# A change to a kernel

A Trainium2 kernel in raw Bass. Each change is traced through the code before it is run; then its result is given, and at the end why.

## The inputs

From the reference program:

~~~python
kernel_name = 'mk_xattn_ffn_d2_seqx_r4_0efcf5'
~~~

The reference program's inputs, by name, type and shape:

~~~text
x: float32 [4, 1024, 256]
ctx_512: float32 [4, 77, 128]
L0_xattn_Wq: float32 [256, 256]
L0_xattn_bq: float32 [256]
L0_xattn_Wk: float32 [128, 256]
L0_xattn_bk: float32 [256]
L0_xattn_Wv: float32 [128, 256]
L0_xattn_bv: float32 [256]
L0_xattn_Wo: float32 [256, 256]
L0_xattn_bo: float32 [256]
L0_ffn_wg: float32 [256, 8]
L0_ffn_w1: float32 [8, 256, 512]
L0_ffn_w3: float32 [8, 256, 512]
L0_ffn_w2: float32 [8, 512, 256]
L1_xattn_Wq: float32 [256, 256]
L1_xattn_Wkv: float32 [512, 128]
L1_xattn_Wo: float32 [256, 256]
L1_ffn_router_W: float32 [256, 15]
L1_ffn_router_b: float32 [15]
L1_ffn_sW1: float32 [256, 256]
L1_ffn_sb1: float32 [256]
L1_ffn_sW2: float32 [256, 256]
L1_ffn_sb2: float32 [256]
L1_ffn_eW1: float32 [15, 256, 256]
L1_ffn_eb1: float32 [15, 256]
L1_ffn_eW2: float32 [15, 256, 256]
L1_ffn_eb2: float32 [15, 256]
~~~

## The kernel

This version passes the check below. Parts that the changes do not touch are left out, as marked.

~~~python
from contextlib import ExitStack
from dataclasses import dataclass
from typing import Callable
import concourse.bass as bass
from concourse import mybir
ALU = mybir.AluOpType
ACT = mybir.ActivationFunctionType
F32 = mybir.dt.float32
F32R = mybir.dt.float32r
I32 = mybir.dt.int32
AX_X = mybir.AxisListType.X
P = 128
BATCH, SEQ, D = 4, 1024, 256
TOK = BATCH * SEQ
NT = TOK // P
GT = 4
GN = GT * P
NG = TOK // GN
GB = SEQ // GN
DC = D // P
KV, CTX = 77, 128
H, DH = 16, 16
HC = H // DC
EPS = 1e-5
E0, CAP, HID0 = 8, 1024, 512
E1, TOP, HID1 = 15, 3, 256
# ... lines 27 to 42 left out
    def inc(self, *event):
        assert self.events[self.n] == event, (self.events[self.n], event)
        self.n += 1
        return self.sem, self.by
# ... lines 47 to 60 left out
def build(nc, A, out):
# ... lines 62 to 65 left out
    def landing(name, events, after=None):
# ... lines 67 to 71 left out
    def matmul3(pe, o, w_hi, w_lo, x_hi, x_lo, first, last):
        pe.matmul(o, w_hi, x_hi, start=first, stop=False)
        pe.matmul(o, w_lo, x_hi, start=False, stop=False)
        return pe.matmul(o, w_hi, x_lo, start=False, stop=last)
    with ctx:
        bank = [ctx.enter_context(nc.psum_tensor(f"bank{i}", [P, BANK], F32)) for i in range(8)]
        x_sb = sb(ctx, "x_sb", [P, NT, D])
# ... lines 79 to 140 left out
        RING, VW = 17, DH + 1
# ... lines 142 to 145 left out
        a_bias = {k: landing("a_in_" + k, [()]) for k in ("bq", "bk", "bo", "bv")}
# ... lines 147 to 151 left out
        a_wo = signal("a_wo", grid(2, 2))
# ... lines 153 to 159 left out
        a_xT_p, a_xT_hi, a_xT_lo = (signal("a_xT_" + k, grid(2, NG, DC)) for k in ("p", "hi", "lo"))
        a_q_p, a_q_hi, a_q_lo = (signal("a_q_" + k, grid(2, NG, DC)) for k in ("p", "hi", "lo"))
# ... lines 162 to 165 left out
        a_max_p, a_nmax = signal("a_max_p", grid(2, NG, 4 * GT)), signal("a_nmax", grid(2, NG, 4 * GT))
        a_nmaxT_p, a_nmaxT = signal("a_nmaxT_p", grid(2, NG)), signal("a_nmaxT", grid(2, NG))
        a_s_p, a_prob = signal("a_s_p", grid(2, NG * NCK)), signal("a_prob", grid(2, NG * NCK))
        a_pv_p, a_recip, a_on = (signal("a_" + k, grid(2, NG, GT)) for k in ("pv_p", "recip", "on"))
        a_oT_p, a_oT_hi, a_oT_lo = (signal("a_oT_" + k, grid(2, NG, DC)) for k in ("p", "hi", "lo"))
        a_y_p, a_y, a_x = (signal("a_" + k, grid(2, NG, 2)) for k in ("y_p", "y", "x"))
        a_yb = signal("a_yb", grid(NG, 2))
        a_neg, a_shift = (signal("a_" + k, grid(range(3, NG))) for k in ("neg", "shift"))
        def attention(L, phase, wq_d, wk_d, wv_d, wo_d, biased):
            q_ln = 2 * L
            def routed(g):
                return L == 1 and g >= 0
            st = ExitStack()
            with st:
# ... lines 180 to 187 left out
                qb = sb(st, n + "qb", [P, 2 * DC])
                wq_hi, wq_lo = sb(st, n + "wq_hi", [P, DC, D], F32R), sb(st, n + "wq_lo", [P, DC, D], F32R)
                wo_hi, wo_lo = sb(st, n + "wo_hi", [P, DC, D], F32R), sb(st, n + "wo_lo", [P, DC, D], F32R)
                if biased:
                    bvb, bob = sb(st, n + "bvb", [P, D]), sb(st, n + "bob", [P, D])
# ... lines 193 to 195 left out
                xT_hi, xT_lo = sb(st, n + "xT_hi", [P, DC, GN], F32R), sb(st, n + "xT_lo", [P, DC, GN], F32R)
                q_hi, q_lo = sb(st, n + "q_hi", [P, DC, GN], F32R), sb(st, n + "q_lo", [P, DC, GN], F32R)
# ... lines 198 to 200 left out
                oT_hi, oT_lo = sb(st, n + "oT_hi", [P, DC, GN], F32R), sb(st, n + "oT_lo", [P, DC, GN], F32R)
                y_sb = [sb(st, n + f"y{i}", [P, 2, D]) for i in range(2)]
# ... lines 203 to 207 left out
            ctx_sb = late[0:KV, 6 * D:6 * D + BATCH * CTX].rearrange("p (b c) -> p b c", b=BATCH)
            ctxT = late[:, 8 * D:8 * D + BATCH * 2 * KV].rearrange("p (b i s) -> p b i s", b=BATCH, i=2)
            ctxl = late[:, 11 * D:11 * D + BATCH * P].rearrange("p (b s) -> p b s", b=BATCH)
            k_lo = oT_lo[:].rearrange("p c n -> p (c n)")[:, 0:DC * BATCH * KV].rearrange("p (c n) -> p c n", c=DC)
# ... lines 212 to 221 stand in the diff
                    m.then_inc(*a_xT_p.inc(L, g, c))
# ... lines 223 to 231 stand in the diff
                    m_, j, half = i // (2 * GT), i // 2 % GT, i % 2
                    b = g // GB
                    if i == 0:
                        e.wait_ge(*(a_kblk(L, b, DC - 1) if b else a_kblk0(L, DC - 1)))
                    e.wait_ge(*a_q_lo(L, g, m_))
                    if i >= 2:
                        e.wait_ge(*a_nmax(L, g, i - 2))
                    elif g >= 3:
                        e.wait_ge(*a_oT_lo(L, g - 3, i))
                    elif g > 0:
                        e.wait_ge(*a_nmax(L, g - 1, 4 * GT - 2 + i))
                    hs = slice(half * HC // 2, (half + 1) * HC // 2)
                    e.matmul(bank[2 + i % 2][:, 0:HC // 2 * KV], q_hi[:, m_, j * P:(j + 1) * P],
                             kblk[b % 2][:, m_, hs, :].rearrange("p h s -> p (h s)"), start=True,
# ... lines 246 to 251 stand in the diff
                def score(g, s):
                    k, b = g * NCK + s, g // GB
# ... lines 254 to 259 left out
                    if k == 0:
                        e.wait_ge(*a_kaug_one(L, BATCH - 1))
# ... lines 262 to 284 left out
                def values(g, i):
                    j, half, r = i // NCK, i % NCK // 5, i % 5
                    w, b, ts = bank[6 + j % 2], g // GB, slice(j * P, (j + 1) * P)
                    if i % NCK == 0:
# ... lines 289 to 295 stand in the diff
                            e.wait_ge(*a_vp(L, BATCH - 1, 4))
                    o = w[:, half * 8 * VW:(half + 1) * 8 * VW]
                    x = prob[:, (g * NCK + half * 5 + r) % RING, ts]
                    if r < 4:
                        wide = 4 if r == 0 else 1
                        e.matmul(o[:, 2 * VW * r:2 * VW * (r + wide)], x,
# ... lines 302 to 309 left out
                def out_turn(g, c):
                    e.wait_ge(*a_on(L, g, GT - 1))
                    if g + 2 < NG:
                        e.wait_ge(*a_nmax(L, g + 2, 4 * GT - 2 + c))
                    elif g > 0:
                        e.wait_ge(*a_oT_lo(L, g - 1, c))
# ... lines 316 to 331 stand in the diff
                for b in range(BATCH):
                    m = e.transpose(bank[2][:, b * KV:(b + 1) * KV], ctx_sb[:, b, :], ident[0:KV, 0:KV])
# ... lines 334 to 336 left out
                for m_ in range(DC):
                    e.matmul(bank[4 + m_][:, 0:BATCH * KV].rearrange("p (b s) -> p b s", b=BATCH),
# ... lines 339 to 346 left out
                top_turn(0)
                for c in range(DC):
                    turn(1, c)
                for m_ in range(DC):
                    query(1, m_)
                for g in range(NG + 1):
                    for i in range(4 * GT):
                        if i % 3 == 0 and g < NG:
                            score(g, i // 3)
                        if g + 1 < NG:
                            top(g + 1, i)
                        if g > 0:
                            for k in range(i * NCK * GT // (4 * GT), (i + 1) * NCK * GT // (4 * GT)):
# ... lines 360 to 400 stand in the diff
                    e.wait_ge(*a_shift(g))
                    e.wait_ge(*a_xT_p(L, g - 1, DC - 1))
                    for j in js:
                        e.activation(xn[:, j, :], x_sb[:, g * GT + j, :], ACT.Identity, bias=shift[:, g % 2, j:j + 1],
                                     scale=ln[2][:, g % 2, 1, j:j + 1]).then_inc(*ln_out[q_ln].inc(g, j))
                def turned(g, c):
                    e.wait_ge(*a_xT_p(L, g, c))
                    if g > 0:
                        e.wait_ge(*a_q_p(L, g - 1, DC - 1))
                    e.activation(xT_hi[:, c, :], bank[c][:, :], ACT.Copy).then_inc(*a_xT_hi.inc(L, g, c))
                def query(g, m_):
                    e.wait_ge(*a_q_p(L, g, m_))
                    if g == 0 and biased:
                        e.wait_ge(*a_bias["bq"]())
# ... lines 415 to 421 stand in the diff
                    r = slice(0, P if s % 5 < 4 else WIDTH[3])
                    e.wait_ge(*a_s_p(L, k))
                    if k == NCK:
                        e.wait_ge(*a_v_p(L, BATCH - 1))
                        e.wait_ge(*a_wo(L, 1))
# ... lines 427 to 431 left out
                def out_turned(g, c):
                    e.wait_ge(*a_oT_p(L, g, c))
                    if g > 0:
                        e.wait_ge(*a_y_p(L, g - 1, 1))
                    e.activation(oT_hi[:, c, :], bank[2 + c][:, :], ACT.Copy).then_inc(*a_oT_hi.inc(L, g, c))
                def back(g, half):
# ... lines 438 to 444 stand in the diff
                e.activation(ctxT[:, :, :, :], ctxT_p.broadcast_to([P, BATCH, 2, KV]), ACT.Copy).then_inc(
                    *a_ctxT.inc(L, 0))
                e.wait_ge(*a_blank(L, "ctxl"))
                e.activation(ctxl.rearrange("p b (j s) -> p b j s", j=4)[:, :, :, 0:REST],
                             ctxT_p[:, :, :, KV - REST:].broadcast_to([P, BATCH, 4, REST]), ACT.Copy).then_inc(
                    *a_ctxT.inc(L, 1))
                e.wait_ge(*a_in["wq"](L))
                e.activation(wq_hi[:], stage_q, ACT.Copy).then_inc(*a_wq_hi.inc(L))
                if biased:
                    e.wait_ge(*a_bias["bk"]())
                else:
                    e.wait_ge(*a_nobias("qb"))
                for m_ in range(DC):
                    e.wait_ge(*a_k_p(L, m_))
                    e.activation(k_hi[:, m_, :], bank[4 + m_][:, 0:BATCH * KV], ACT.Identity,
                                 bias=qb[:, DC + m_:DC + m_ + 1]).then_inc(*a_k_hi.inc(L, m_))
                if L == 0:
                    e.wait_ge(*const("half"))
                def one_hot(b):
                    e.activation(kaug[96:96 + H, :, b, :, :],
                                 ident[96:96 + H, 96:96 + H].rearrange("p (r i o) -> p r i o", i=2, o=1).broadcast_to(
                                     [H, NPAIR, 2, KV]), ACT.Copy).then_inc(*a_kaug_one.inc(L, b))
# ... lines 467 to 489 left out
                for c in range(DC):
                    turned(1, c)
                for m_ in range(DC):
                    query(1, m_)
                for g in range(NG + 1):
# ... lines 495 to 522 stand in the diff
                    e.wait_ge(*a_xT_hi(L, g, c))
                    e.tensor_tensor(xT_lo[:, c, :], bank[c][:, :], f(xT_hi[:, c, :]), ALU.subtract).then_inc(
# ... lines 525 to 531 stand in the diff
                    m_, j, half = i // (2 * GT), i // 2 % GT, i % 2
                    h0 = m_ * HC + half * HC // 2
# ... lines 534 to 536 left out
                    e.tensor_reduce(nmax[:, j, h0:h0 + HC // 2],
                                    bank[2 + i % 2][:, 0:HC // 2 * KV].rearrange("p (h s) -> p h s", s=KV), AX_X,
                                    ALU.max, negate=True).then_inc(*a_nmax.inc(L, g, i))
                def top_turned(g):
# ... lines 541 to 544 left out
                    e.tensor_copy(nmaxT[:, :], bank[0][0:H, :]).then_inc(*a_nmaxT.inc(L, g))
                def make_values(b):
                    e.wait_ge(*a_v_p(L, b))
                    if b == 0 and biased:
                        e.wait_ge(*a_bias["bv"]())
# ... lines 550 to 557 left out
                def normalise(g, j):
# ... lines 559 to 563 left out
                    else:
                        e.wait_ge(*a_vp(L, BATCH - 1, 4))
# ... lines 566 to 575 left out
                def norm(g, part):
                    if part == 0:
                        e.wait_ge(*x_io[g]("load" if L == 0 else "reload"))
                        if g >= 3:
                            e.wait_ge(*ln_out[q_ln](g - 2, GT - 1))
                    ln_sums(e, q_ln, g, ln, range(2 * part, 2 * part + 2))
                    if part == 1:
                        ln_variance(e, q_ln, g, ln)
                        if L == 1 and g >= 3:
                            e.tensor_scalar(neg[:, g % 2, :], ln[1][:, g % 2, :, 0], -1.0, None, ALU.mult).then_inc(
                                *a_neg.inc(g))
# ... lines 587 to 599 left out
                else:
                    e.wait_ge(*a_nobias("qb"))
# ... lines 602 to 616 left out
                if biased:
                    e.wait_ge(*a_bias["bq"]())
# ... lines 619 to 627 left out
                for m_ in range(DC):
                    query(1, m_)
                for g in range(NG + 1):
                    for i in range(4 * GT):
                        if g + 1 < NG:
                            top(g + 1, i)
                        if g > 0 and i % 4 == 0 and i > 0:
# ... lines 635 to 671 stand in the diff
                    ln_root(e, q_ln, g, ln)
                    if g > 0:
                        e.wait_ge(*a_xT_p(L, g - 1, DC - 1))
                    ln_apply(e, q_ln, g, ln, xn, range(GT))
                def scaled(g):
                    ln_root(e, q_ln, g, ln)
                    e.wait_ge(*ln_rstd(q_ln, g))
                    e.wait_ge(*a_neg(g))
                    e.tensor_tensor(shift[:, g % 2, :], neg[:, g % 2, :], ln[2][:, g % 2, 1, :], ALU.mult).then_inc(
                        *a_shift.inc(g))
                def key_block(b):
                    if b == 1:
                        e.wait_ge(*a_k_hi(L, DC - 1))
                    else:
                        e.wait_ge(*a_max_p(L, (b - 1) * GB - 1, 4 * GT - 1))
# ... lines 687 to 765 left out
                e.tensor_copy(vl[:, :, :, :, 1, DH], rest[:].rearrange("p (b c r) -> p b c r", b=1, c=1).broadcast_to(
                    [P, BATCH, DC, 4])).then_inc(*a_blank.inc(L, "one_l"))
                e.wait_ge(*a_blank(L, "one_l"))
                e.wait_ge(*a_kaug_hi2(L))
                e.wait_ge(*a_kaug_one(L, BATCH - 1))
# ... lines 771 to 774 left out
                normed(2)
                key_block(1)
                e.wait_ge(*a_in["wo"](L))
                e.tensor_copy(wo_hi[:], stage_o).then_inc(*a_wo.inc(L, 0))
                e.wait_ge(*a_wo(L, 0))
                e.tensor_tensor(wo_lo[:], stage_o, f(wo_hi[:]), ALU.subtract).then_inc(*a_wo.inc(L, 1))
                for b in range(BATCH):
# ... lines 782 to 812 stand in the diff
                    after(e, phase)
            def sp(e):
                def load_x(g):
                    ts = slice(g * GT, (g + 1) * GT)
                    if L == 0:
                        e.dma_start(x_sb[:, ts, :], x_in[:, ts, :]).then_inc(*x_io[g].inc("load"))
                    else:
                        e.dma_start(x_sb[:, ts, :], rows(acc_d)[:, ts, :]).then_inc(*x_io[g].inc("reload"))
                def augment(g, m_):
                    u = (g * DC + m_) % 3
                    e.wait_ge(*a_q_lo(L, g, m_))
# ... lines 824 to 830 left out
                def augment_max(g):
                    e.wait_ge(*a_nmaxT(L, g))
# ... lines 833 to 844 left out
                if biased:
                    e.dma_start(qb[:, 0:DC], A["L0_xattn_bq"]).then_inc(*a_bias["bq"].inc())
# ... lines 847 to 892 left out
        def expert_choice(phase, score, slot, stage, wts):
            st = ExitStack()
            with st:
# ... lines 896 to 900 left out
                lg, pr = sb(st, n + "lg", [P, NT, E0]), sb(st, n + "pr", [P, NT, E0])
# ... lines 902 to 912 left out
            logits = bank[7]
# ... lines 914 to 916 left out
            def pe(e):
                def turn(g):
                    e.wait_ge(*ln_out[1](g, GT - 1))
                    for c in range(DC):
                        i = 2 * g + c
                        if i >= 3:
                            e.wait_ge(*g_xT((i - 3) // 2, (i - 3) % 2))
                        for j in range(GT):
                            m = e.transpose(bank[i % 3][:, j * P:(j + 1) * P],
                                            xn[:, g * GT + j, c * P:(c + 1) * P], ident[:, :])
                        m.then_inc(*g_xT_p.inc(g, c))
# ... lines 928 to 978 left out
            def dve(e):
                def norm(g, part):
                    if part == 0:
                        ln_sums(e, 1, g, ln, range(GT))
                        ln_variance(e, 1, g, ln)
                    else:
                        ln_apply(e, 1, g, ln, xn[:, g * GT:(g + 1) * GT, :], range(GT))
# ... lines 986 to 1048 left out
                e.tensor_tensor_scan(rank[:], gt[:], zeros[:], 0.0, ALU.add, ALU.add).then_inc(*g_sel.inc("place"))
# ... lines 1050 to 1079 left out
            def sp(e):
# ... lines 1081 to 1083 left out
                for g in range(NG):
                    ts = slice(g * GT, (g + 1) * GT)
# ... lines 1086 to 1121 left out
        def experts_swiglu(phase, st, score, slot, stage, wts):
# ... lines 1123 to 1168 left out
                def turn(i, c):
                    if i > 0:
                        e.wait_ge(*s_xT_lo(i - 1, c))
                    e.wait_ge(*s_xs(i, GT - 1))
                    for j in range(GT):
                        m = e.transpose(bank[c][:, j * P:(j + 1) * P], xs[:, j, c * P:(c + 1) * P], ident[:, :])
                    m.then_inc(*s_xT_p.inc(i, c))
# ... lines 1176 to 1222 left out
            def act(e):
# ... lines 1224 to 1228 left out
                def scaled(i):
                    x, half = divmod(i, NBE)
                    e.wait_ge(*s_gather[i % 3](i, GT - 1))
                    e.wait_ge(*s_list(x, "weight"))
                    if i > 0:
                        e.wait_ge(*s_xT_p(i - 1, DC - 1))
                    for j in range(GT):
                        at = half * GT + j
                        e.activation(xs[:, j, :], xg[i % 3][:, j, :], ACT.Copy, scale=weight[:, x, at:at + 1]).then_inc(
                            *s_xs.inc(i, j))
                def turned(i, c):
                    e.wait_ge(*s_xT_p(i, c))
                    if i >= 2:
                        e.wait_ge(*s_h_p(i - 2, HCH - 1, 1))
                    e.activation(xT[i % 2][0][:, c, :], bank[c][:, :], ACT.Copy).then_inc(*s_xT_hi.inc(i, c))
# ... lines 1244 to 1281 left out
            def dve(e):
# ... lines 1283 to 1329 left out
                def turned(i, c):
                    e.wait_ge(*s_xT_hi(i, c))
                    e.tensor_tensor(xT[i % 2][1][:, c, :], bank[c][:, :], f(xT[i % 2][0][:, c, :]),
                                    ALU.subtract).then_inc(*s_xT_lo.inc(i, c))
# ... lines 1334 to 1453 left out
        r_xT_p, r_x32, r_logit_p = (signal("r_" + k, grid(NG, 2)) for k in ("xT_p", "x32", "logit_p"))
        r_exp, r_tail = signal("r_exp", grid(NG)), signal("r_tail", grid(NG))
        r_top = signal("r_top", [(g,) + k for g in range(NG) for k in
                                 [("logit",), ("max",), ("diff",), ("sum",), ("recip",)]
                                 + [(k, j) for j in range(GT) for k in ("top8", "index")]
                                 + [("number",), ("weight",), ("chosen",), ("sel",)] + [("count", j) for j in range(GT)]
                                 + [("carry",)] * (g + 1 < NG) + [("place",), ("slots",), ("slot_f",), ("slot",)]])
# ... lines 1461 to 1466 left out
            "expert_min", "expert_int", "pick")])
        class Route:
# ... lines 1469 to 1474 stand in the diff
                self.stats, self.mv = sb(st, n + "stats", [P, GT, 6]), sb(st, n + "mv", [P, GT, 2])
                self.var, self.neg = sb(st, n + "var", [P, GT]), sb(st, n + "neg", [P, GT])
                self.rw, self.rb = sb(st, n + "rw", [P, DC, E1]), sb(st, n + "rb", [P, E1])
# ... lines 1478 to 1480 left out
                self.pr, self.sel, self.place = (sb(st, n + k, [P, GT, E1]) for k in ("pr", "sel", "place"))
                self.chosen = sb(st, n + "chosen", [P, GT, TOP, E1])
# ... lines 1483 to 1492 stand in the diff
                                        self.rec[g % XR][:, 2 * half + o, c * P:(c + 1) * P], ident[:, :])
                m.then_inc(*r_xT_p.inc(g, half))
            def pe_logits(self, e, g, half):
# ... lines 1496 to 1505 stand in the diff
                e.wait_ge(*r_top(g, "count", GT - 2))
                if g == 0:
# ... lines 1508 to 1514 stand in the diff
                    *r_rank_p.inc(g))
            def act_apply(self, e, g):
# ... lines 1517 to 1519 left out
                for j in range(GT):
                    t = g * GT + j
                    e.activation(self.rec[g % XR][:, j, 0:D], x_sb[:, t, :], ACT.Identity, bias=self.shift[:, t:t + 1],
                                 scale=self.rstd[:, t:t + 1]).then_inc(*ln_out[3].inc(g, j))
            def act_turned(self, e, g, half):
# ... lines 1525 to 1531 stand in the diff
                e.activation(self.pr[:], self.pr[:], ACT.Exp).then_inc(*r_exp.inc(g))
            def act_behind(self, e, g):
                e.wait_ge(*r_top(g, "weight"))
                e.wait_ge(*r_shift(g, 0))
                e.activation(self.rec[g % XR][:, :, D:REC], self.tail[:, g % 2, :, :, :].rearrange("p t a k -> p t (a k)"),
                             ACT.Copy).then_inc(*r_tail.inc(g))
            def dve_sums(self, e, g, part):
                if part == 0:
                    e.wait_ge(*a_x(1, g, 1))
                    if g > 0:
                        e.wait_ge(*r_shift(g - 1, 1))
                if part < 2:
                    for j in (2 * part, 2 * part + 1):
                        e.bn_stats(self.stats[:, j, :], x_sb[:, g * GT + j, :]).then_inc(*r_stats.inc(g, j))
# ... lines 1546 to 1552 left out
            def over_e(self, a):
                return a.rearrange("p (t o) -> p t o", o=1).broadcast_to([P, GT, E1])
            def dve_logit(self, e, g):
                pr, red = self.pr, self.red
# ... lines 1557 to 1563 stand in the diff
                e.tensor_reduce(red[:, 0, :], pr[:], AX_X, ALU.max).then_inc(*r_top.inc(g, "max"))
                e.wait_ge(*r_top(g, "max"))
                e.tensor_tensor(pr[:], pr[:], self.over_e(red[:, 0, :]), ALU.subtract).then_inc(*r_top.inc(g, "diff"))
            def dve_sum(self, e, g):
                e.wait_ge(*r_exp(g))
                e.tensor_reduce(self.red[:, 1, :], self.pr[:], AX_X, ALU.add).then_inc(*r_top.inc(g, "sum"))
                e.wait_ge(*r_top(g, "sum"))
                e.reciprocal(self.red[:, 2, :], self.red[:, 1, :]).then_inc(*r_top.inc(g, "recip"))
            def dve_top(self, e, g, js):
                for j in js:
                    e.max(self.gates8[:, j, :], self.pr[:, j, :]).then_inc(*r_top.inc(g, "top8", j))
                    e.wait_ge(*r_top(g, "top8", j))
                    e.max_index(self.index[:, j, :], self.gates8[:, j, :], self.pr[:, j, :]).then_inc(
                        *r_top.inc(g, "index", j))
            def dve_number(self, e, g):
# ... lines 1579 to 1593 left out
            def dve_count(self, e, g):
# ... lines 1595 to 1604 left out
                if g + 1 < NG:
                    e.wait_ge(*r_top(g, "count", GT - 1))
                    if g > 0:
                        e.wait_ge(*r_rank_p(g - 1))
# ... lines 1609 to 1615 stand in the diff
                                self.place[:].rearrange("p t (o e) -> p t o e", o=1).broadcast_to([P, GT, TOP, E1]),
                                ALU.mult).then_inc(*r_top.inc(g, "slots"))
# ... lines 1618 to 1635 left out
            def pool_root(self, e, g):
                ts = slice(g * GT, (g + 1) * GT)
# ... lines 1638 to 1642 left out
                e.tensor_tensor(self.rstd[:, ts], self.var[:], neg_half[:, :], ALU.pow).then_inc(*r_rstd.inc(g))
                e.wait_ge(*r_rstd(g))
                e.tensor_tensor(self.shift[:, ts], self.neg[:], self.rstd[:, ts], ALU.mult).then_inc(*r_shift.inc(g, 1))
            def pool_send(self, e, g, js):
                e.wait_ge(*r_top(g, "slot"))
                e.wait_ge(*r_tail(g))
                for j in js:
                    for k in range(TOP):
                        e.indirect_dma_start(
                            out=slots_d, out_offset=bass.IndirectOffsetOnAxis(ap=self.slot_i[:, g % 2, j, k:k + 1], axis=0),
                            in_=self.rec[g % XR][:, j, :], in_offset=None).then_inc(*r_sent[g % XR].inc(g, j, k))
# ... lines 1654 to 1659 left out
        def router(phase, keep, room, braw, blo, row_expert, row_n, blank, per, per_i, end_i):
            bias, pick, sw_hi, sw_lo, rstd, shift, expert_f, expert_i, row_i, w_hi, w_lo = keep
            past = room[:].rearrange("p c n -> p (c n)")[:, 0:NBLK * E1].rearrange("p (b e) -> p b e", e=E1)
            blocks, blkf = room[:, 3, 120:120 + NBLK], room[:, 3, 240:240 + 2 * NBLK].rearrange("p (k b) -> p k b", k=2)
            LAST = (NG - 2, NG - 1)
            def pe(e):
# ... lines 1666 to 1672 stand in the diff
                e.wait_ge(*r_top(NG - 1, "place"))
                e.matmul(bank[7][:, 64:64 + E1], route.all1[:, 0:1].broadcast_to([P, P]),
                         route.count[:, (NG - 1) % 2, GT, :], start=True, stop=True).then_inc(*r_total_p.inc())
# ... lines 1676 to 1691 left out
            def dve(e):
                for part in range(3):
                    route.dve_sums(e, NG - 1, part)
                e.memset(f(bias[:]), 0.0).then_inc(*r_bias.inc("blank"))
                for g in LAST:
# ... lines 1697 to 1702 left out
                    if g + 1 < NG:
                        e.wait_ge(*r_bias("blank"))
                        e.wait_ge(*r_braw(1, 3))
                        e.tensor_copy(bias[0:2 * NE, :, :], braw[:]).then_inc(*r_bias.inc("hi"))
# ... lines 1707 to 1809 left out
        class Shared:
# ... lines 1811 to 1813 left out
            def turn(self, e, g):
                e.wait_ge(*f_xn(g))
                for c in range(DC):
                    e.wait_ge(*(f_x_lo(g - 1, c) if g else b_xT_lo(NU - 1)))
                    for j in range(GT):
                        m = e.transpose(bank[c][:, j * P:(j + 1) * P], self.xn[:, j, c * P:(c + 1) * P], ident[:, :])
                    m.then_inc(*f_xT_p.inc(g, c))
            def hidden(self, e, g):
                x_hi, x_lo = self.x[g % 2]
                for m_ in range(N2):
                    ws, w = slice(m_ * P, (m_ + 1) * P), bank[2 + m_][:, :]
# ... lines 1825 to 1831 left out
            def apply(self, e, g):
                if g:
                    e.wait_ge(*f_xT_p(g - 1, DC - 1))
                for j in range(GT):
                    t = g * GT + j
                    m = e.activation(self.xn[:, j, :], x_sb[:, t, :], ACT.Identity, bias=self.shift[:, t:t + 1],
                                     scale=self.rstd[:, t:t + 1])
                m.then_inc(*f_xn.inc(g))
            def turned(self, e, g):
                for c in range(DC):
                    e.wait_ge(*f_xT_p(g, c))
                    e.activation(self.x[g % 2][0][c], bank[c][:, :], ACT.Copy).then_inc(*f_x_hi.inc(g, c))
# ... lines 1844 to 1870 left out
        def experts_relu(keep, xg, xT, h32, hT, y_sb, own, place, ids, xn):
            bias, pick, sw_hi, sw_lo, rstd, shift, expert_f, expert_i, row_i, w_hi, w_lo = keep
# ... lines 1873 to 1876 left out
            def pe(e):
                expert = {}
                def turn(w, src):
                    for c in range(2):
                        for j in range(CB):
                            m = e.transpose(w[:, (c * CB + j) * P:(c * CB + j + 1) * P], src[:, j, c * P:(c + 1) * P],
                                            ident[:, :])
                    return m
# ... lines 1885 to 2070 left out
                def add(g, k, to, what):
                    e.tensor_tensor(to, what, to, ALU.add).then_inc(*f_sum.inc(g, k))
# ... lines 2073 to 2198 left out
~~~

## The check

Each version is built for the chip and then run in the instruction-level simulator with its race detector on. The run must end, and the outputs must be finite and agree with the reference within bounds. A version can fail by a data race, a semaphore race, a deadlock, NaN or inf, wrong values, a read of memory that it has not written, or a refusal by the build. The simulator fills memory that was never written with NaN and refuses most reads of bytes that still belong to an earlier tile.

## Change 1, to the kernel above

~~~diff
--- before.py
+++ after.py
@@ -212,10 +212,12 @@
             vt = on
             def pe(e):
                 def turn(g, c):
-                    if g > 0 and c == 0:
-                        e.wait_ge(*a_nmaxT(L, g - 1))
-                    elif g > 0:
-                        e.wait_ge(*a_q_lo(L, g - 1, 1))
+                    if g == 1 and c == 0:
+                        e.wait_ge(*a_nmaxT(L, 0))
+                    if g > 0:
+                        e.wait_ge(*a_q_lo(L, g - 1, 1 - c))
+                    if g >= 4 and c == 1:
+                        e.wait_ge(*a_y(L, g - 4, 1))
                     e.wait_ge(*(ln_out[q_ln](g, GT - 1) if g else ln_first(q_ln, GT - 1)))
                     for j in range(GT):
                         m = e.transpose(bank[c][:, j * P:(j + 1) * P], xn[:, j, c * P:(c + 1) * P], ident[:, :])
@@ -223,9 +225,11 @@
                 def query(g, m_):
                     e.wait_ge(*a_xT_lo(L, g, DC - 1))
                     e.wait_ge(*a_wq_lo(L))
+                    if m_ == 1 and g > 1:
+                        e.wait_ge(*a_nmaxT(L, g - 1))
                     ws = slice(m_ * P, (m_ + 1) * P)
                     for c in range(DC):
-                        m = matmul3(e, bank[m_][:, :], wq_hi[:, c, ws], wq_lo[:, c, ws], xT_hi[:, c, :],
+                        m = matmul3(e, bank[1 - m_][:, :], wq_hi[:, c, ws], wq_lo[:, c, ws], xT_hi[:, c, :],
                                     xT_lo[:, c, :], c == 0, c == DC - 1)
                     m.then_inc(*a_q_p.inc(L, g, m_))
                 def top(g, i):
@@ -246,6 +250,8 @@
                              stop=True).then_inc(*a_max_p.inc(L, g, i))
                 def top_turn(g):
                     e.wait_ge(*a_nmax(L, g, 4 * GT - 1))
+                    if 0 < g < NG - 1:
+                        e.wait_ge(*a_xT_lo(L, g + 1, 0))
                     for j in range(GT):
                         m = e.transpose(bank[0][0:H, j * P:(j + 1) * P], nmax[:, j, :], ident[:, :])
                     m.then_inc(*a_nmaxT_p.inc(L, g))
@@ -289,7 +295,7 @@
                         if j >= 2:
                             e.wait_ge(*a_on(L, g, j - 2))
                         elif g > 0:
-                            e.wait_ge(*a_y(L, g - 1, j))
+                            e.wait_ge(*a_on(L, g - 1, j + 2))
                     if i == 0:
                         e.wait_ge(*a_prob(L, g * NCK + NCK - 1))
                         if g == 0:
@@ -316,16 +322,22 @@
                     for j in range(GT):
                         m = e.transpose(bank[2 + c][:, j * P:(j + 1) * P], on[:, j, c * P:(c + 1) * P], ident[:, :])
                     m.then_inc(*a_oT_p.inc(L, g, c))
-                def back(g, half):
-                    w = bank[6 + half]
-                    e.wait_ge(*a_oT_lo(L, g, DC - 1))
-                    e.wait_ge(*a_wo(L, 1))
-                    for o in range(2):
-                        ts = slice((2 * half + o) * P, (2 * half + o + 1) * P)
-                        for c in range(DC):
-                            m = matmul3(e, w[:, o * D:(o + 1) * D], oT_hi[:, c, ts], oT_lo[:, c, ts], wo_hi[:, c, :],
-                                        wo_lo[:, c, :], c == 0, c == DC - 1)
-                    m.then_inc(*a_y_p.inc(L, g, half))
+                def back(g, k):
+                    half, o, c, t = k // 12, k // 6 % 2, k // 3 % 2, k % 3
+                    if k == 0:
+                        e.wait_ge(*a_oT_lo(L, g, DC - 1))
+                        e.wait_ge(*a_wo(L, 1))
+                        if g + 3 < NG:
+                            e.wait_ge(*a_q_lo(L, g + 3, 0))
+                        if g > 0:
+                            e.wait_ge(*a_y(L, g - 1, 1))
+                    elif k == 12:
+                        e.wait_ge(*a_y(L, g, 0))
+                    ts = slice((2 * half + o) * P, (2 * half + o + 1) * P)
+                    m = e.matmul(bank[1][:, o * D:(o + 1) * D], (oT_lo if t == 1 else oT_hi)[:, c, ts],
+                                 (wo_lo if t == 2 else wo_hi)[:, c, :], start=(k % 6 == 0), stop=(k % 6 == 5))
+                    if k % 12 == 11:
+                        m.then_inc(*a_y_p.inc(L, g, half))
                 if L == 0:
                     e.wait_ge(*const("half"))
                 e.wait_ge(*a_in["ctx"](L))
@@ -360,41 +372,42 @@
                                 values(g - 1, k)
                         elif i % 4 == 3:
                             make_values(i // 4)
-                        if routed(g - 3) and i in (2, 3):
-                            if i == 3 and g + 1 < NG:
-                                e.wait_ge(*a_q_lo(L, g + 1, 1))
-                            route.pe_turn(e, g - 3, i - 2)
-                        elif routed(g - 3) and i in (5, 8):
-                            route.pe_logits(e, g - 3, i // 8)
-                    if g + 1 < NG:
+                        if g > 1 and i in (0, 1, 2, 4, 5, 6):
+                            at = (0, 4, 8, 8, 12, 16, 20)[i]
+                            for k in range(at, at + 4):
+                                back(g - 2, k)
                         if routed(g - 3):
-                            e.wait_ge(*r_top(g - 3, "logit"))
-                        top_turn(g + 1)
+                            if i == 2:
+                                e.wait_ge(*(a_q_lo(L, g + 1, 1) if g + 1 < NG else a_nmaxT(L, NG - 1)))
+                                route.pe_turn(e, g - 3, 0)
+                            elif i == 4:
+                                route.pe_logits(e, g - 3, 0)
+                                route.pe_turn(e, g - 3, 1)
+                            elif i == 6:
+                                route.pe_logits(e, g - 3, 1)
+                        if g + 2 < NG and i in (8, 9):
+                            turn(g + 2, i - 8)
                     if g < NG:
                         score(g, 6)
                     if g + 2 < NG:
-                        for c in range(DC):
-                            turn(g + 2, c)
+                        query(g + 2, 0)
+                    if g + 1 < NG:
+                        top_turn(g + 1)
                     if g < NG:
                         score(g, 7)
                     if g > 0:
                         for c in range(DC):
                             out_turn(g - 1, c)
                     if routed(g - 3):
-                        e.wait_ge(*a_on(L, g - 1, 2))
                         route.pe_ranks(e, g - 3)
                     if g < NG:
                         score(g, 8)
                     if g + 2 < NG:
-                        for m_ in range(DC):
-                            query(g + 2, m_)
+                        query(g + 2, 1)
                     if g < NG:
                         score(g, 9)
-                    if g > 0:
-                        if routed(g - 3):
-                            e.wait_ge(*r_top(g - 3, "place"))
-                        for half in range(2):
-                            back(g - 1, half)
+                for k in range(24):
+                    back(NG - 1, k)
                 end_of(e, phase)
             def act(e):
                 def apply(g, js):
@@ -415,7 +428,7 @@
                     if g > 0:
                         e.wait_ge(*a_qaug[((g - 1) * DC + m_) % 3](L, g - 1, m_, 11))
                         e.wait_ge(*a_max_p(L, g - 1, 4 * GT - 1))
-                    e.activation(q_hi[:, m_, :], bank[m_][:, :], ACT.Identity, bias=qb[:, m_:m_ + 1]).then_inc(
+                    e.activation(q_hi[:, m_, :], bank[1 - m_][:, :], ACT.Identity, bias=qb[:, m_:m_ + 1]).then_inc(
                         *a_q_hi.inc(L, g, m_))
                 def exp(g, s):
                     k = g * NCK + s
@@ -438,7 +451,7 @@
                     e.wait_ge(*a_y_p(L, g, half))
                     if g > 0:
                         e.wait_ge(*a_x(L, g - 1, half))
-                    e.activation(y_sb[half][:].rearrange("p j d -> p (j d)"), bank[6 + half][:, :], ACT.Copy).then_inc(
+                    e.activation(y_sb[half][:].rearrange("p j d -> p (j d)"), bank[1][:, :], ACT.Copy).then_inc(
                         *a_y.inc(L, g, half))
                 ctxT_p = bank[2][:, 0:BATCH * KV].rearrange("p (b i s) -> p b i s", b=BATCH, i=1)
                 e.wait_ge(*a_ctxT_p(L))
@@ -495,28 +508,34 @@
                     for s in range(NCK):
                         if g < NG:
                             exp(g, s)
-                        if routed(g - 3) and s in (1, 2):
-                            route.act_turned(e, g - 3, s - 1)
-                        if L == 1 and s in (3, 4) and 3 <= g + 2 < NG:
-                            apply(g + 2, range(2 * s - 6, 2 * s - 4))
-                        if routed(g - 3) and s == 3:
-                            route.act_exponent(e, g - 3)
-                        if routed(g - 3) and s == 5:
+                        if s == 0 and g > 1:
+                            back(g - 2, 0)
+                        if s in (0, 1) and routed(g - 3):
+                            if s == 1 and 3 <= g + 2 < NG:
+                                apply(g + 2, (0, 1))
+                            route.act_turned(e, g - 3, s)
+                        elif s == 1 and L == 1 and 3 <= g + 2 < NG:
+                            apply(g + 2, (0, 1))
+                        if s == 2:
+                            if g > 1:
+                                back(g - 2, 1)
+                            if L == 1 and 3 <= g + 2 < NG:
+                                apply(g + 2, (2, 3))
+                            if routed(g - 3):
+                                route.act_exponent(e, g - 3)
+                        if s in (2, 3) and g + 2 < NG:
+                            turned(g + 2, s - 2)
+                        if s == 5 and routed(g - 3):
                             route.act_behind(e, g - 3)
-                        if s == 6 and g + 2 < NG:
-                            for c in range(DC):
-                                turned(g + 2, c)
+                        if s in (6, 8) and g + 2 < NG:
+                            query(g + 2, s // 8)
                         if s == 7 and g > 0:
                             for c in range(DC):
                                 out_turned(g - 1, c)
-                        if s == 8 and g + 2 < NG:
-                            for m_ in range(DC):
-                                query(g + 2, m_)
-                        if s == 9 and g > 0:
-                            for half in range(2):
-                                back(g - 1, half)
                     if routed(g - 2):
                         route.act_apply(e, g - 2)
+                for half in range(2):
+                    back(NG - 1, half)
                 end_of(e, phase)
             def dve(e):
                 def turned(g, c):
@@ -525,7 +544,7 @@
                         *a_xT_lo.inc(L, g, c))
                 def query(g, m_):
                     e.wait_ge(*a_q_hi(L, g, m_))
-                    e.scalar_tensor_tensor(out=q_lo[:, m_, :], in0=bank[m_][:, :], scalar=qb[:, m_:m_ + 1],
+                    e.scalar_tensor_tensor(out=q_lo[:, m_, :], in0=bank[1 - m_][:, :], scalar=qb[:, m_:m_ + 1],
                                            in1=f(q_hi[:, m_, :]), op0=ALU.add, op1=ALU.subtract).then_inc(
                         *a_q_lo.inc(L, g, m_))
                 def top(g, i):
@@ -635,37 +654,41 @@
                             normalise(g - 1, i // 4 - 1)
                         elif g == 0 and i % 4 == 3:
                             make_values(i // 4)
-                        if routed(g - 2) and i in (1, 2, 3):
-                            route.dve_sums(e, g - 2, i - 1)
+                        if g + 3 < NG and i in (1, 2):
+                            norm(g + 3, i - 1)
                         if routed(g - 3):
-                            if i == 9:
+                            if i == 7:
                                 route.dve_logit(e, g - 3)
-                            elif i == 10:
+                            elif i == 9:
                                 route.dve_sum(e, g - 3)
-                            elif i in (11, 13):
-                                route.dve_top(e, g - 3, (0, 1) if i == 11 else (2, 3))
+                                route.dve_top(e, g - 3, (0,))
+                            elif i in (10, 11):
+                                route.dve_top(e, g - 3, (i - 9,))
+                            elif i == 13:
+                                route.dve_top(e, g - 3, (3,))
+                                route.dve_number(e, g - 3)
                             elif i == 14:
-                                route.dve_number(e, g - 3)
-                            elif i == 15:
                                 route.dve_count(e, g - 3)
+                        if g + 2 < NG and i in (10, 11):
+                            turned(g + 2, i - 10)
                     if g > 0:
                         normalise(g - 1, GT - 1)
+                    if routed(g - 2):
+                        route.dve_sums(e, g - 2, 0)
+                        route.dve_sums(e, g - 2, 1)
                     if g + 1 < NG:
                         top_turned(g + 1)
-                    if g + 3 < NG:
-                        for part in range(2):
-                            norm(g + 3, part)
                     if g + 2 < NG:
-                        for c in range(DC):
-                            turned(g + 2, c)
+                        query(g + 2, 0)
+                    if routed(g - 2):
+                        route.dve_sums(e, g - 2, 2)
                     if g > 0:
                         for c in range(DC):
                             out_turned(g - 1, c)
+                    if g + 2 < NG:
+                        query(g + 2, 1)
                     if routed(g - 3):
                         route.dve_place(e, g - 3)
-                    if g + 2 < NG:
-                        for m_ in range(DC):
-                            query(g + 2, m_)
                 end_of(e, phase)
             def pool(e):
                 def normed(g):
@@ -782,31 +805,35 @@
                     make_values(b)
                 if L == 1:
                     route.pool_consts(e)
+                def add(g):
+                    for half in range(2):
+                        xt = x_sb[:, g * GT + 2 * half:g * GT + 2 * half + 2, :]
+                        e.wait_ge(*a_y(L, g, half))
+                        if biased:
+                            if g == 0 and half == 0:
+                                e.wait_ge(*a_bias["bo"]())
+                            e.tensor_tensor(y_sb[half][:], y_sb[half][:],
+                                            bob[:].rearrange("p (o d) -> p o d", o=1).broadcast_to([P, 2, D]),
+                                            ALU.add).then_inc(*a_yb.inc(g, half))
+                            e.wait_ge(*a_yb(g, half))
+                        e.tensor_tensor(xt, y_sb[half][:], xt, ALU.add).then_inc(*a_x.inc(L, g, half))
                 for g in range(NG + 1):
                     if routed(g - 4):
-                        route.pool_send(e, g - 4, range(2))
+                        route.pool_send(e, g - 4, range(3))
+                    if g > 1:
+                        add(g - 2)
+                    if routed(g - 4):
+                        route.pool_send(e, g - 4, (3,))
+                    if g % GB == 1 and (g + 1) // GB + 1 < BATCH:
+                        key_block((g + 1) // GB + 1)
+                    if g + 3 < NG:
+                        if L == 0:
+                            normed(g + 3)
+                        else:
+                            scaled(g + 3)
                     if routed(g - 2):
                         route.pool_root(e, g - 2)
-                    if routed(g - 4):
-                        route.pool_send(e, g - 4, range(2, GT))
-                    if g + 3 < NG and L == 0:
-                        normed(g + 3)
-                    elif g + 3 < NG:
-                        scaled(g + 3)
-                    if g % GB == 1 and (g + 1) // GB + 1 < BATCH:
-                        key_block((g + 1) // GB + 1)
-                    if g > 0:
-                        for half in range(2):
-                            xt = x_sb[:, (g - 1) * GT + 2 * half:(g - 1) * GT + 2 * half + 2, :]
-                            e.wait_ge(*a_y(L, g - 1, half))
-                            if biased:
-                                if g == 1 and half == 0:
-                                    e.wait_ge(*a_bias["bo"]())
-                                e.tensor_tensor(y_sb[half][:], y_sb[half][:],
-                                                bob[:].rearrange("p (o d) -> p o d", o=1).broadcast_to([P, 2, D]),
-                                                ALU.add).then_inc(*a_yb.inc(g - 1, half))
-                                e.wait_ge(*a_yb(g - 1, half))
-                            e.tensor_tensor(xt, y_sb[half][:], xt, ALU.add).then_inc(*a_x.inc(L, g - 1, half))
+                add(NG - 1)
                 if L == 0:
                     end_of(e, phase)
                 else:
@@ -1469,6 +1496,7 @@
             def __init__(self, st, rstd, shift):
                 n = "rt_"
                 self.rstd, self.shift = rstd, shift
+                self.logits, self.ranks = bank[6][:, H * VW:H * VW + GT * E1], bank[7][:, H * VW:H * VW + GT * E1]
                 self.rec = [sb(st, n + f"rec{i}", [P, GT, REC]) for i in range(XR)]
                 self.x32 = sb(st, n + "x32", [P, DC, 2, P])
                 self.lower, self.all1 = sb(st, n + "lower", [P, P]), sb(st, n + "all1", [P, E1])
@@ -1483,10 +1511,12 @@
                 self.red, self.count = sb(st, n + "red", [P, 3, GT]), sb(st, n + "count", [P, 2, GT + 1, E1])
                 self.slot_f, self.slot_i = sb(st, n + "slot_f", [P, GT, TOP]), sb(st, n + "slot_i", [P, 2, GT, TOP], I32)
             def pe_turn(self, e, g, half):
-                w = bank[half]
+                w = bank[0]
                 e.wait_ge(*ln_out[3](g, GT - 1))
-                if g > 0:
-                    e.wait_ge(*r_top(g - 1, "logit"))
+                if half:
+                    e.wait_ge(*r_x32(g, 0))
+                elif g > 0:
+                    e.wait_ge(*r_x32(g - 1, 1))
                 for c in range(DC):
                     for o in range(2):
                         m = e.transpose(w[:, (2 * c + o) * P:(2 * c + o + 1) * P],
@@ -1496,10 +1526,12 @@
                 e.wait_ge(*r_x32(g, half))
                 if g == 0:
                     e.wait_ge(*r_in["rw"]())
+                elif half == 0:
+                    e.wait_ge(*r_top(g - 1, "logit"))
                 for o in range(2):
                     at = (2 * half + o) * E1
                     for c in range(DC):
-                        m = e.matmul(bank[0][:, at:at + E1], self.x32[:, c, o, :], self.rw[:, c, :], start=(c == 0),
+                        m = e.matmul(self.logits[:, at:at + E1], self.x32[:, c, o, :], self.rw[:, c, :], start=(c == 0),
                                      stop=(c == DC - 1))
                 m.then_inc(*r_logit_p.inc(g, half))
             def pe_ranks(self, e, g):
@@ -1508,7 +1540,7 @@
                     e.wait_ge(*r_const("lower"))
                 else:
                     e.wait_ge(*r_top(g - 1, "place"))
-                w = bank[6][:, 0:GT * E1]
+                w = self.ranks
                 e.matmul(w, self.lower[:], self.sel[:].rearrange("p t e -> p (t e)"), start=True, stop=False)
                 e.matmul(w, self.all1[:, 0:1].broadcast_to([P, P]),
                          self.count[:, g % 2, 0:GT, :].rearrange("p t e -> p (t e)"), start=False, stop=True).then_inc(
@@ -1525,7 +1557,7 @@
                 e.wait_ge(*r_xT_p(g, half))
                 if half:
                     e.wait_ge(*r_logit_p(g, 0))
-                e.activation(self.x32[:].rearrange("p c o n -> p (c o n)"), bank[half][:, :], ACT.Copy).then_inc(
+                e.activation(self.x32[:].rearrange("p c o n -> p (c o n)"), bank[0][:, :], ACT.Copy).then_inc(
                     *r_x32.inc(g, half))
             def act_exponent(self, e, g):
                 e.wait_ge(*r_top(g, "diff"))
@@ -1557,7 +1589,7 @@
                 e.wait_ge(*r_logit_p(g, 1))
                 if g == 0:
                     e.wait_ge(*r_in["rb"]())
-                e.tensor_tensor(pr[:], bank[0][:, 0:GT * E1].rearrange("p (t e) -> p t e", e=E1),
+                e.tensor_tensor(pr[:], self.logits.rearrange("p (t e) -> p t e", e=E1),
                                 self.rb[:].rearrange("p (o e) -> p o e", o=1).broadcast_to([P, GT, E1]),
                                 ALU.add).then_inc(*r_top.inc(g, "logit"))
                 e.wait_ge(*r_top(g, "logit"))
@@ -1609,7 +1641,7 @@
                     e.tensor_copy(count[:, (g + 1) % 2, 0, :], count[:, g % 2, GT, :]).then_inc(*r_top.inc(g, "carry"))
             def dve_place(self, e, g):
                 e.wait_ge(*r_rank_p(g))
-                e.tensor_tensor(self.place[:].rearrange("p t e -> p (t e)"), bank[6][:, 0:GT * E1],
+                e.tensor_tensor(self.place[:].rearrange("p t e -> p (t e)"), self.ranks,
                                 self.base[:].rearrange("p t e -> p (t e)"), ALU.add).then_inc(*r_top.inc(g, "place"))
                 e.wait_ge(*r_top(g, "place"))
                 e.tensor_tensor(self.chosen[:], self.chosen[:],
@@ -1666,7 +1698,6 @@
                 for g in LAST:
                     for half in range(2):
                         route.pe_turn(e, g, half)
-                    for half in range(2):
                         route.pe_logits(e, g, half)
                     route.pe_ranks(e, g)
                 e.wait_ge(*r_top(NG - 1, "count", GT - 1))
~~~

### Trace

1. Hunks, in order.
- PE `turn`: new waits `a_nmaxT(0)`, `a_q_lo(g-1,1-c)`, `a_y(g-4,1)`; banks 0, 1.
- PE `query`: output moves to `bank[1 - m_]`, with a wait `a_nmaxT(g-1)` for m_=1. ACT and DVE `query` read the same swapped bank.
- `top_turn`: waits `a_xT_lo(g+1,0)`; bank 0.
- `values`: `a_y(g-1,j)` becomes `a_on(g-1,j+2)`; banks 6, 7.
- `back`: 24 single matmuls, all in bank 1; ACT `back` reads bank 1.
- PE, ACT, DVE and Pool loops: reordered. `back` and `add` run two groups behind, with a tail for NG-1.
- Route: turns use bank 0. Logits move to bank 6 and ranks to bank 7, columns 272..331 (H*VW=272, GT*E1=60). The router loop interleaves turn and logits.

2. Bounds and operands. NG=8 and NCK=10. Column 332 is below 512. `values` writes `half*8*VW` up to 272, so no bytes are shared. In `back`, t=0 is hi·hi, t=1 is `oT_lo`·`wo_hi` and t=2 is `oT_hi`·`wo_lo`, the same three products as `matmul3`. The table `(0,4,8,8,12,16,20)[i]` gives k=0-3, 4-7, 8-11, 12-15, 16-19, 20-23 for i=0,1,2,4,5,6; i=3 is skipped. All 24 are covered once, `a_y_p` rising at k=11 and k=23.

3. Do the starts in bank 1 damage a sum? k=6 has start=True and clears the bits of the whole bank, but the o=0 sum ended at k=5. Nothing else writes bank 1 between i=0 and i=6; `turn(g+2,1)` comes at i=9. The sums stay whole.

4. Do starts in bank 6 damage `values`? Its k range at i is 2.5·i: i=3 ends at k=9, i=4 has 10, 11 and i=6 has 15, 16. Logits are issued after those, at i=4 and i=6, when PE is on j=1, bank 7. The j=0 sums in bank 6 are done; j=2 begins at k=20, i=8. Ranks are issued after `out_turn`, when every j is done. No open group loses its bits.

5. Bank 0 through iteration g=5. `pe_turn(2,0)` at i=2 waits `a_q_lo(6,1)`. `pe_turn(2,1)` waits `r_x32(2,0)`. `pe_logits(2,1)` at i=6 waits `r_x32(2,1)`, so bank 0 is read before `turn(7,0)` at i=8. `top_turn(6)` waits `a_xT_lo(7,0)`, and `query(7,1)` waits `a_nmaxT(6)`. At g=7 and g=8 `pe_turn` waits `a_nmaxT(7)`. For the skipped wait in `top_turn(7)`, `top(7,i)` has already waited `a_q_lo(7,1)`. First trip: `turn(1,0)` waits `a_nmaxT(0)`, and `query(1,1)` waits `a_xT_lo(1,1)`, which follows the read of c=0 on DVE.

6. Bank 1. `back(3,0)` in iteration 5 waits `a_q_lo(6,0)` and `a_y(2,1)`; k=12 waits `a_y(3,0)`; `turn(7,1)` waits `a_y(3,1)`. `query(7,0)` follows `a_xT_lo(7,1)`. For `back(5)`, `g + 3 < NG` is false, but `top(7,...)` has waited `a_q_lo(7,0)`. For g=2, 3 the missing `a_y` in `turn` has no earlier `back` to protect against.

7. Banks 6, 7 in `values`: j=0, 1 wait for the `a_on` of j=2, 3 of the previous group, the last readers of those bytes. The old `a_y` is not needed because `back` left these banks.

8. Can PE and ACT deadlock at g=5? ACT s=0 needs score 0 (i=0), `a_y_p(3,0)` (i=2) and `r_xT_p(2,0)` (i=2). PE i=4 needs those reads. ACT s=1 needs score 1 (i=3), `a_shift(7)` (Pool iteration 4) and the turn at i=4. ACT s=2 needs score 2, `a_y_p(3,1)` (i=6), then `diff` from DVE i=7. PE i=8 needs `ln_out` of group 7, given on ACT before `act_exponent`. ACT then turns c=0 at s=2 and c=1 at s=3, where score 3 is PE i=9. DVE takes them at i=10, 11. No circle.

9. Tail of the iteration. PE `query(7,0)` needs `a_xT_lo(7,1)` from DVE i=11; ACT reads it at s=6. DVE `top_turned(6)` precedes its `query(7,0)`, and PE issues `top_turn(6)` without waiting for that query. `query(7,1)` then waits `a_nmaxT(6)`; ACT takes it at s=8 and DVE after `out_turned`. `dve_place` waits ranks issued before score 8. This order closes.

10. Pool. `add(3)` in iteration 5 waits ACT s=0 and s=2; ACT `back(3,half)` waits `a_x(2,half)` from Pool iteration 4. `scaled(8)` is absent at g=5. At g=4 `scaled(7)` waits `a_neg(7)`, which DVE raises at i=2. `dve_sums(3)` waits `a_x(1,3,1)` from `add(3)`, before `pool_root(3)` waits the sums. After the loop `add(7)` waits ACT's tail `back(7,half)`. In L=0 `normed(g+3)` waits `a_xT_p(g+2,1)`, PE i=9, which relies only on earlier Pool work.

11. Buffers with moved waits. DVE `norm(g+3)` waits `ln_out(g+1)`, freeing the two-deep slot. `x32` half 1 waits `r_logit_p(g,0)`; half 0 follows `r_xT_p(g,0)`, queued behind the previous group's logits, and matmuls complete in order. `oT_hi` waits `a_y_p(g-1,1)`. The `r_top` event order logit, sum, top, number, count, place is kept. The rec ring waits are left out.

12. Do two engines meet in one bank? PE logits (i=4) write bank 6 at 272+ while DVE `normalise(g-1,0)` may read 0..271; no printed wait joins them. Likewise `dve_logit` (DVE i=7) may read while `values` j=2 (PE i=8) writes, since `top(g+1,8)` waits only nmax 6. The bytes are disjoint. The Trainium skill's PSUM page says such a pair on one bank and quadrant collides on silicon whatever the columns. Whether the check's detector flags disjoint bytes in a bank is not settled by the printed lines; this stays open.

13. Ranks in bank 7: `dve_place` against `values(g,j=1)` in the next iteration. `top(g+2,4)` has waited nmax 2, behind `dve_place` on DVE's strict queue. `pe_ranks` follows `a_on(g-1,3)` through `out_turn`. This pair is ordered even by bank.

14. Router. Group 6 logits wait `r_top(5,"logit")`; `pe_turn(7,0)` waits `r_x32(6,1)`. The total in bank 7, columns 64..78, waits "place" of group 7. ACT's half 1 needs `r_logit_p(g,0)`, issued before the second turn, so the interleaving holds.

15. Weighing. Every overlapping byte has an ordering line, and no circle or lost sum was found. The riskiest new access is the logits in bank 6; for bytes it is closed by columns `H * VW` onward, and for reuse by `r_top(g - 1, "logit")`. The remaining risk is the same-bank overlap of step 12, which would be a data race if judged by bank. A pass is somewhat more likely.

Verdict before the run: it passes the check (chance of passing: 62 in 100).

### Result

The version failed with a data race.

~~~text
PsumBankConflict: PSUM bank conflict (core 0): DVE READ(bank6) and the earlier PE WRITE(bank6) both use PSUM bank 6, partitions 0-31, and nothing orders them: the earlier instruction is PE instruction #3523 and engine DVE is only synchronized with PE instructions through #3513.
Prior Instruction I-16319 :  PE Matmult out=[dt.float32@bank6_set+287:[[512, 128], [1, 15]]] in=[dt.float32@rt_rw_set+15:[[30, 128], [1, 15]], dt.float32@rt_x32_set+384:[[512, 128], [1, 128]]] start_tensor_calc=False stop_tensor_calc=True tile_size=(128, 128) tile_position=(0, 0)  update:S[s_r_logit_p]++1
Current Instruction I-9593 : DVE Reciprocal wait:S[s_a_pv_p]>=41 out=[dt.float32@a1_recip_set:[[64, 128], [1, 16]]] in=[dt.float32@bank6_set+16:[[512, 128], [17, 16]]]  update:S[s_a_recip]++1
~~~

## Trying a fix

Step 12 found it: PE #3523, `pe_logits(0,0)`, meets DVE `normalise(2,0)`, whose wait is 41, in bank 6. Its second pair needs "logit" before `values` j=2. Step 13 fails at g=8, where no `top` orders `dve_place(4)` before bank 7's `values(7,10)`; "place" is awaited.

~~~diff
--- before.py
+++ after.py
@@ -381,9 +381,14 @@
                                 e.wait_ge(*(a_q_lo(L, g + 1, 1) if g + 1 < NG else a_nmaxT(L, NG - 1)))
                                 route.pe_turn(e, g - 3, 0)
+                                if g > 3:
+                                    e.wait_ge(*r_top(g - 4, "place"))
                             elif i == 4:
+                                e.wait_ge(*a_on(L, g - 1, 0))
                                 route.pe_logits(e, g - 3, 0)
                                 route.pe_turn(e, g - 3, 1)
                             elif i == 6:
                                 route.pe_logits(e, g - 3, 1)
+                            elif i == 7:
+                                e.wait_ge(*r_top(g - 3, "logit"))
                         if g + 2 < NG and i in (8, 9):
                             turn(g + 2, i - 8)
~~~

The `a_on` wait follows DVE's bank 6 reads, and the "logit" wait precedes `values(g-1,20)`. PE has issued top 4 and top 7 before these waits, so DVE can reach both signals; "place" needs only ranks already issued. No cycle shows. Left-out record-ring and tail-buffer waits, now reached under the reordered loops, remain the chief risk, but a pass is likely. Chance of passing: 80 in 100.

The patched version passed the check.

The pass confirms that no unordered bank pair remains in the simulated run; the patched version was not run on a chip. It cures the logits fault. The failing run reported only the pair that the `a_on` wait orders; neither the "logit" wait nor the "place" wait was run alone. "Step 13 fails at g=8" is too narrow: g=7 also has no `top`, and `g > 3` covers both. There, "issued top 4 and top 7" does not hold. "place" could wait until just before k=10, at i=4.

## Why change 1 failed

The message and the Trainium skill's PSUM page give the rule: two engines on one bank and quadrant must be ordered, whatever the columns. Before the change the logits stood in bank 0, with `"logit"` awaited before `top_turn`. The ranks stood in bank 6, between the wait for `a_on(L, g - 1, 2)` and the wait for `"place"` before `back`. Logits now share a bank with `values` and its DVE reads, and those guards are gone.

The ranks in bank 7 break the same rule at two places. In iterations 7 and 8 no `top` is issued, so nothing printed orders `dve_place(3)` or `dve_place(4)` before the next iteration's `values` k=10. The failing run stopped before it got there.

On a chip (not run) the skill reports `PSUM_COLLISION` and mostly wrong reads when such accesses overlap, so harm is possible there.

The trace in hindsight. Step 12 named the right pair, then left it open as "not settled by the printed lines". The check's list does not mention PSUM banks, but the PSUM page says to guard by bank and quadrant. Step 15 judged by bytes and forecast a pass. Step 4 had asked only about lost bits.

Step 13 is false at the end. It calls the ranks pair "ordered even by bank" because "`top(g+2,4)` has waited nmax 2", but `g + 1 < NG` is false in iterations 7 and 8. The patched version closes this with `r_top(g - 4, "place")` at i=2; no run showed that conflict by itself.

To carry over. When a change parks a small result in spare columns of a PSUM bank that another engine uses, order both its write and its read against every access that another engine makes to the same bank and quadrant, not just to those bytes. Repeat the check in the last iterations, where guarded instructions and their waits disappear.
